# A change to a kernel

A Trainium2 kernel in raw Bass. Each change is traced through the code before it is run; then its result is given, and at the end why.

## The inputs

From the reference program:

~~~python
kernel_name = 'mk_decoder_preln_d1_seqx_r4_af5c03'
~~~

The reference program's inputs, by name, type and shape:

~~~text
x: float32 [8, 256, 512]
ctx_2048: float32 [8, 256, 512]
L0_attn_Wq: float32 [512, 512]
L0_attn_Wkv: float32 [512, 512]
L0_attn_Wo: float32 [512, 512]
L0_attn_bo: float32 [512]
L0_xattn_ssm_kernel: float32 [32, 512]
L0_xattn_D: float32 [32]
L0_ffn_gate_w: float32 [64, 512]
L0_ffn_e_bias: float32 [64]
L0_ffn_w1: float32 [64, 256, 512]
L0_ffn_w2: float32 [64, 512, 256]
L0_ffn_shared_up_w: float32 [1024, 512]
L0_ffn_shared_down_w: float32 [512, 1024]
~~~

## The kernel

This version passes the check below. Parts that the changes do not touch are left out, as marked.

~~~python
import numpy as np
from contextlib import ExitStack
import concourse.bass as bass
from concourse import mybir
P = 128
B, S, D = 8, 256, 512
T = B * S
NT = T // P
DC = D // P
H, KVH, HD = 16, 8, 32
NEG = -1e9
WIN, GLOB = 128, 64
PAIRS = B // 2
QB = 3
SH, SD = 32, 8
NPAIR = 36
E, K, NG, TKG, CAP, I = 64, 6, 8, 4, 128, 256
SHD = 1024
ROWS = T + P
XW = D + E
EPS = 1e-5
TILES3 = list(range(1, NT, 2)) + list(range(0, NT, 2))
NBANK = 8
class Fills:
    def __init__(self, before, names, times=1):
        self.before, self.at, per = list(before), {}, [0] * NBANK
        for name, bank in names:
            assert name not in self.at, name
            self.at[name] = (bank, per[bank])
            per[bank] += 1
        self.per = per
        self.after = [a + times * b for a, b in zip(before, per)]
    def bank(self, name):
        return self.at[name][0]
    def free(self, name, i=0):
        bank, n = self.at[name]
        return (self.before[bank] + n + 1) + i * self.per[bank]
    def drained(self, name, i=0):
        return self.free(name, i) + 1
    def all_drained(self, bank):
        return self.after[bank] + 1
    def filled(self, name, i=0):
        bank, n = self.at[name]
        return (self.before[bank] + n + 1) + i * self.per[bank]
def program(nc, a, out):
    f32, u32 = mybir.dt.float32, mybir.dt.uint32
    ALU, ACT, AX = mybir.AluOpType, mybir.ActivationFunctionType, mybir.AxisListType
    V, G, A, TE = nc.vector, nc.gpsimd, nc.scalar, nc.tensor
    ds = bass.ds
    toep = nc.dram_tensor("toeplitz_rows", (SH, P + D), f32, kind="Internal").ap()
    xrows = nc.dram_tensor("token_rows", (ROWS, XW), f32, kind="Internal").ap()
    ctx = ExitStack()
    with ctx:
        def sb(name, shape, dt=f32):
            return ctx.enter_context(nc.sbuf_tensor(name, shape, dt))
        def sem(name):
            return ctx.enter_context(nc.semaphore(name))
        X = sb("residual", [P, NT, D])
        QT2 = sb("features_T", [P, DC, T])
        x3T = QT2
        ident = sb("ident", [P, P])
# ... lines 62 to 76 left out
        AREA = 34400
        arena = sb("arena", [P, AREA])
        place = [0]
        def carve(shape, at=None, rows=P):
            n = int(np.prod(shape))
            if at is not None:
                place[0] = at
            v = arena[0:rows, place[0]:place[0] + n]
            place[0] += n
            assert place[0] <= AREA, place[0]
            if len(shape) > 1:
                names = "abcde"[:len(shape)]
                v = v.rearrange(f"p ({' '.join(names)}) -> p {' '.join(names)}",
                                **{c: s for c, s in zip(names, shape)})
            return v
        wq = carve([DC, D], at=0)
        wkv = carve([DC, D])
        wo = carve([DC, D])
# ... lines 95 to 106 left out
        vkey = carve([2, QB, D // 2])
        prob = carve([2, KVH, QB, P])
        pT = carve([KVH, QB, P])
        negmax = carve([2, KVH, QB])
        rowsum = carve([2, KVH, QB])
        rinv = carve([2, KVH, QB])
        inv_s = carve([64])
        asum = carve([4])
        edec = carve([4])
        cgate = carve([3])
        spare = QT2[:].rearrange("p c t -> p (c t)")
        kbd = spare[:, 0:3072].rearrange("p (b c g t) -> p b c g t", b=2, c=2, g=4)
        tq = spare[:, 3072:3072 + 3 * D].rearrange("p (m d) -> p m d", m=3)
        tk = spare[:, 3072 + 3 * D:3072 + 9 * D // 2].rearrange("p (m d) -> p m d", m=3)
        osb = spare[:, 5376:6912].rearrange("p (b q d) -> p b q d", b=2, q=QB)
        oT = carve([2, 4, S])
        NTR = 4
        tring = carve([NTR, D], at=0)
        cring = carve([NTR, DC * B, 12])
        O2 = carve([DC, B, S])
        kvb = carve([NTR, DC * B, NPAIR], at=11904)
# ... lines 128 to 132 left out
        NW = 4
# ... lines 134 to 139 left out
        NX = 4
        x3 = carve([NX, D], at=0)
        W = carve([NT, E], at=9216)
# ... lines 143 to 161 left out
        UE = 8
# ... lines 163 to 169 left out
        ps = ctx.enter_context(nc.psum_tensor("ps", [P, NBANK, 512], f32))
        full = [sem(f"bank{k}_filled") for k in range(NBANK)]
        empt = [sem(f"bank{k}_drained") for k in range(NBANK)]
# ... lines 173 to 184 left out
        asum_ready = sem("asum_ready")
        edec_ready = sem("edec_ready")
        cgate_ready = sem("cgate_ready")
        tq_ready = sem("rope_cos_part_ready")
        rope_ready = sem("rope_ready")
        max_ready = sem("row_max_ready")
        prob_ready = sem("prob_ready")
        stats2_ready = sem("ln2_stats_ready")
        rstd2_ready = sem("ln2_rstd_ready")
        xl2_ready = sem("xl2_ready")
        head_loaded = [sem(f"head_slot{k}_loaded") for k in range(NTR)]
        kv_ready = sem("kv_products_ready")
        qx_ready = sem("q_cyclic_ready")
# ... lines 198 to 226 left out
        turn = [0]
        def rot(*fills):
            for f in fills:
                names.append((f, turn[0] % NBANK))
                turn[0] += 1
        def scores(b, c):
            rot(*[("s", b, c, q) for q in range(QB)])
        def prepared_fills(part):
            rot(*{"xT": [("xT", u) for u in range(4)],
                  "qk": [(f, m) for m in range(3) for f in "qk"],
                  "kqT": [(f, m) for m in range(3) for f in ("kT", "qT")]}[part])
        def pair_fills(more):
# ... lines 239 to 243 left out
            if more:
                prepared_fills("xT")
            rot(*[("pT", 0, 1, q) for q in range(QB)])
            scores(1, 1)
            if more:
                prepared_fills("qk")
            rot(*[("pv", 0, q) for q in range(QB)])
            rot(*[("pT", 1, 0, q) for q in range(QB)])
            rot(*[("pT", 1, 1, q) for q in range(QB)])
            rot(("mean", 0), *[("oT", 0, c) for c in range(2)])
            if more:
                prepared_fills("kqT")
            rot(*[("pv", 1, q) for q in range(QB)])
            rot(("mean", 1), ("wo", 0, 0), *[("oT", 1, c) for c in range(2)])
            rot(("wo", 0, 1), ("wo", 1, 0), ("wo", 1, 1))
        for part in ("xT", "qk", "kqT"):
            prepared_fills(part)
        FA0 = Fills([0] * NBANK, names)
        names = []
        pair_fills(True)
        FA = Fills(FA0.after, names, PAIRS - 1)
        names = []
        pair_fills(False)
        FA1 = Fills(FA.after, names)
        FQ = Fills(FA1.after, [(("x2T", t), 4 + t % 4) for t in range(NT)])
# ... lines 269 to 272 left out
        FC = Fills(FQ.after, names)
# ... lines 274 to 277 left out
        FS = Fills(FC.after, names)
        FE = Fills(FS.after, [(("xgT", s), s % 2) for s in range(UE)] + [(("h", s), 2 + s % 2) for s in range(UE)]
# ... lines 280 to 283 left out
        def _(sp):
# ... lines 285 to 300 left out
            sp.dma_start(toep[:], kpad[:]).then_inc(toep_written, 16)
            sp.wait_ge(full[FA1.bank(("vlo",))], FA1.filled(("vlo",)))
            sp.wait_ge(toep_written, 16)
            toep_v = bass.AP(toep.tensor, 1, [[P + D, SH], [1, P], [1, D]])
# ... lines 305 to 325 left out
        def _(pool):
# ... lines 327 to 333 left out
            G.drain()
            G.affine_select(out=ident[:], in_=ident[:], compare_op=ALU.not_equal, fill=1.0, base=0,
                            pattern=[[-1, P]], channel_multiplier=1).then_inc(consts_ready, 1)
            def ln1_rstd(i):
                pool.wait_ge(stats_ready, i + 1)
                G.tensor_tensor(rstd1[:], rstd1[:], minus_half[:, 0:4], ALU.pow).then_inc(rstd_ready, 1)
            def prepare(F, n, i):
                pool.wait_ge(xln_ready, i * 4 + 4)
                G.tensor_tensor(X[:, ds(i * 4, 4), :], X[:, ds(i * 4, 4), :],
                                bo.unsqueeze(1).broadcast_to((P, 4, D)), ALU.add).then_inc(bo_added, 1)
                for m in range(3):
                    cos = rope[:, min(m, 1), 0, :]
                    for f in "kq":
                        pool.wait_ge(empt[F.bank((f, m))], F.drained((f, m), n))
                    G.tensor_tensor(tk[:, m, :].rearrange("p (h d) -> p h d", d=HD),
                                    ks[:, m, :].rearrange("p (h d) -> p h d", d=HD),
                                    cos.unsqueeze(1).broadcast_to((P, KVH, HD)), ALU.mult)
                    G.tensor_tensor(tq[:, m, :].rearrange("p (h d) -> p h d", d=HD),
                                    qs[:, m, :].rearrange("p (h d) -> p h d", d=HD),
                                    cos.unsqueeze(1).broadcast_to((P, H, HD)), ALU.mult).then_inc(tq_ready, 1)
            ln1_rstd(0)
            pool.wait_ge(tables_loaded, 16 * 4)
            prepare(FA0, 0, 0)
            pool.wait_ge(small_loaded, 32)
            G.tensor_tensor(kpad[:, P:P + 1], kpad[:, P:P + 1], dcol[:], ALU.add).then_inc(pad_ready, 1)
            with pool.Fori(0, PAIRS - 1) as i:
                ln1_rstd(i + 1)
                prepare(FA, i, i + 1)
            def pair_products(s, i):
                pool.wait_ge(head_loaded[s], i * 32 + 32)
                pool.wait_ge(conv_filled[s], i + 1)
                c = cring[:, s, :, :]
                G.tensor_tensor(kvb[:, s, :, 0:32].rearrange("p m (d i) -> p m d i", d=4),
                                c[:, :, 0:SD].unsqueeze(2).broadcast_to((P, DC * B, 4, SD)),
                                bass.AP(c.tensor, c.offset, [list(c.ap[0]), [12, DC * B], [1, 4], [1, SD]]),
                                ALU.mult)
                G.tensor_tensor(kvb[:, s, :, 32:36], c[:, :, 0:4], c[:, :, 4:8], ALU.mult).then_inc(kv_ready, 1)
            def half_sums(s, i):
                pool.wait_ge(conv_used[s], i + 2)
                pv = prodb[:, s % 2, 2 * B:, :, :].rearrange("p m j k -> p (m j) k")
                G.tensor_tensor(halfsum[:, s % 2].rearrange("p m j k -> p (m j) k"), pv[:, :, 0:4], pv[:, :, 4:8],
                                ALU.add).then_inc(half_ready, 1)
# ... lines 376 to 409 left out
            def gather(s):
                pool.indirect_dma_start(xg[:, s, :], None, xrows, bass.IndirectOffsetOnAxis(ap=idxg[:, s:s + 1], axis=0))\
                    .then_inc(xg_loaded[s], 16)
            def scatter(s, i, before):
                pool.wait_ge(y_ready[s % 2], i * (UE // 2) + (s // 2 + 2))
                if before is not None:
                    pool.wait_ge(added, before)
                    pool.sem_inc(scatter_landed, 1)
                pool.indirect_dma_start(out, bass.IndirectOffsetOnAxis(ap=idxs[:, s % 2:s % 2 + 1], axis=0),
                                        ysb[:, s % 2, :], None, compute_op=ALU.add).then_inc(added, 16)
            def scatter_tile(i):
                pool.wait_ge(tile_ready, i + 2)
                pool.wait_ge(added, i * (16 * (UE + 1)) + 16 * UE)
                pool.sem_inc(scatter_landed, 1)
                pool.indirect_dma_start(out, bass.IndirectOffsetOnAxis(ap=idxt[:, 0:1], axis=0),
                                        ytile, None, compute_op=ALU.add).then_inc(added, 16)
# ... lines 426 to 440 left out
        def _(act):
            def load(dst, name, s):
                act.dma_start(dst, a[name]).then_inc(s, 16)
            load(wq, "wq", w_loaded)
            load(wkv, "wkv", w_loaded)
# ... lines 446 to 450 left out
            load(dcol[:], "skip", small_loaded)
            def evacuate(fills, name, i, dst, src, scale=None):
                bank = fills.bank(name)
                act.wait_ge(full[bank], fills.filled(name, i))
                kw = {} if scale is None else {"scale": scale}
                A.activation(dst, src, ACT.Copy, **kw).then_inc(empt[bank], 1)
            def quad(bank, rows=P):
                return ps[0:rows, bank, :].rearrange("p (c t) -> p c t", c=4)
            def exps(b, c, i):
                for q in range(QB):
                    act.wait_ge(max_ready, i * 12 + ((2 * b + c) * QB + q + 1))
                    for k in range(4 * c, 4 * c + 4):
                        ins = A.activation(prob[:, b, k, q, :], prob[:, b, k, q, :], ACT.Exp,
                                           bias=negmax[:, b, k, q:q + 1], scale=1.0,
                                           accum_out=rowsum[:, b, k, q:q + 1])
                    ins.then_inc(prob_ready, 1)
            def probs_T(F, n, b, c):
                for q in (0, 2):
                    name = ("pT", b, c, q)
                    evacuate(F, name, n, pT[:, 4 * c:4 * c + 4, q, :], quad(F.bank(name)))
            def attended_T(F, n, b):
                for c in range(2):
                    name = ("oT", b, c)
                    evacuate(F, name, n,
                             oT[:, b, 2 * c:2 * c + 2, 64:S].rearrange("p r (q t) -> p q r t", q=QB),
                             ps[:, F.bank(name), 0:3 * P].rearrange("p (q r t) -> p q r t", q=QB, r=2))
            def gate_exps(i):
                act.wait_ge(asum_ready, i + 1)
                A.activation(edec, asum, ACT.Exp, scale=-1.0).then_inc(edec_ready, 1)
            def tokens_T(F, n):
                for u in range(4):
                    name = ("xT", u)
                    src = quad(F.bank(name))
                    if u == 2:
                        act.wait_ge(full[F.bank(name)], F.filled(name, n))
                        A.activation(xlnT[:, :, 1, 64:P], src[:, :, 0:64], ACT.Copy)
                        A.activation(xlnT[:, :, 1, 0:64], src[:, :, 64:P], ACT.Copy).then_inc(empt[F.bank(name)], 1)
                    else:
                        evacuate(F, name, n, xlnT[:, :, {0: 0, 1: 2, 3: 3}[u], :], src)
            def lower_v(F, n):
                bank = F.bank(("vlo",))
                act.wait_ge(full[bank], F.filled(("vlo",), n))
                A.activation(vlo, ps[:, bank, :].rearrange("p (b d) -> p b d", b=2), ACT.Copy)
                for b in range(2):
                    rows = slice(64, P) if b == 0 else slice(0, 64)
                    for q in (1, 2):
                        ins = A.activation(vkey[0:64, b, q, :], ps[rows, bank, b * 256:(b + 1) * 256], ACT.Copy)
                ins.then_inc(empt[bank], 1)
            def qk(F, n, i):
                act.wait_ge(cgate_ready, i + 1)
                for m in range(3):
                    evacuate(F, ("q", m), n, qs[:, m, :], ps[:, F.bank(("q", m)), :], scale=cgate[:, m:m + 1])
                    evacuate(F, ("k", m), n, ks[:, m, :], ps[:, F.bank(("k", m)), 0:D // 2])
            def qk_T(F, n):
                bank = F.bank(("kT", 0))
                act.wait_ge(full[bank], F.filled(("kT", 0), n))
                for g in range(4):
                    rows = slice(32 * g, 32 * g + 32)
                    ins = A.activation(kbd[rows, :, :, g, 0:64],
                                       ps[rows, bank, 0:2 * P].rearrange("p (c b t) -> p b c t", c=2, b=2), ACT.Copy)
                ins.then_inc(empt[bank], 1)
                for m in range(3):
                    evacuate(F, ("qT", m), n, qT[:, m, :, :, :].rearrange("p n k t -> p k n t"),
                             quad(F.bank(("qT", m))).rearrange("p k (n t) -> p k n t", n=2))
            def attention(F, n, i, more):
                exps(0, 0, i)
                exps(0, 1, i)
                lower_v(F, n)
                probs_T(F, n, 0, 0)
                if more:
                    tokens_T(F, n)
                probs_T(F, n, 0, 1)
                exps(1, 0, i)
                if more:
                    gate_exps(i + 1)
                exps(1, 1, i)
                if more:
                    qk(F, n, i + 1)
                probs_T(F, n, 1, 0)
                probs_T(F, n, 1, 1)
                attended_T(F, n, 0)
                if more:
                    qk_T(F, n)
                attended_T(F, n, 1)
            tokens_T(FA0, 0)
            gate_exps(0)
            qk(FA0, 0, 0)
            qk_T(FA0, 0)
            with act.Fori(0, PAIRS - 1) as i:
                attention(FA, i, i, True)
# ... lines 541 to 551 left out
            with act.Fori(0, SH // NTR) as i:
                for s in range(NTR):
                    h = i * NTR + s
                    act.wait_ge(conv_used[s], i + 1)
                    A.activation(qx[:, s, :, 0:SD], qv[:, :, ds(h * SD, SD)], ACT.Copy)
                    A.activation(qx[:, s, :, SD:12], qv[:, :, ds(h * SD, 4)], ACT.Copy).then_inc(qx_ready, 1)
            for t in range(0, NT, 2):
                evacuate(FC, ("o", t), 0, oeven[:, t // 2, :], ps[:, FC.bank(("o", t)), :])
# ... lines 560 to 562 left out
            for k in range(2):
                act.wait_ge(full[2 + k], FC.filled(("logit", k)))
                A.activation(t1[:, 8 * k:8 * k + 8, :], ps[:, 2 + k, :].rearrange("p (t e) -> p t e", e=E),
                             ACT.Exp, scale=-1.0).then_inc(empt[2 + k], 1)
            out_v = out[0:T, :].rearrange("(t p) d -> p t d", p=P)
            act.dma_start(out_v[:, NT // 2:, :], X[:, NT // 2:, :]).then_inc(out_written, 16)
            for k in range(NX):
                act.wait_ge(x3_written[k], 16 * (NT // NX))
            for c in range(2):
                for j in range(SHD // P):
                    bank = FS.bank(("up", c, j))
                    act.wait_ge(full[bank], FS.filled(("up", c, j)))
                    A.activation(hid[:, c % 2, j, :], ps[:, bank, :], ACT.Relu).then_inc(empt[bank], 1)
            for c in range(2):
                act.wait_ge(empt[FS.bank(("dn", c, 3))], FS.drained(("dn", c, 3)))
                act.dma_start(out_v[:, 4 * c:4 * c + 4, :], X[:, 4 * c:4 * c + 4, :]).then_inc(out_written, 16)
            with act.Fori(0, E // UE) as i:
                for s in range(UE):
                    evacuate(FE, ("xgT", s), i, xgT[:, s % 2, :, :], quad(FE.bank(("xgT", s))))
                    if s in (2, 4):
                        k = s // 2 - 1
                        if k == 0:
                            act.wait_ge(empt[7], FE.free(("tile_dn",), i))
                        act.wait_ge(full[6], FE.filled(("tile_up", k), i))
                        A.activation(htile[:, 4 * k:4 * k + 4, :].rearrange("p j t -> p (j t)"), ps[:, 6, :], ACT.Relu).then_inc(empt[6], 1)
                    bank = FE.bank(("h", s))
                    act.wait_ge(full[bank], FE.filled(("h", s), i))
                    act.wait_ge(hsq_ready, i * UE + max(s, 1))
                    A.activation(hrel[:, s % 2, :, :].rearrange("p c t -> p (c t)"), ps[:, bank, 0:2 * P], ACT.Relu)\
                     .then_inc(empt[bank], 1)
        @block.vector
        def _(dve):
            def heads(v):
                return v.rearrange("p (h d) -> p h d", d=HD)
            def scores_out(F, n, b, c):
                for q in range(QB + 1):
                    if q < QB:
                        bank = F.bank(("s", b, c, q))
                        dve.wait_ge(full[bank], F.filled(("s", b, c, q), n))
                        V.scalar_tensor_tensor(prob[:, b, 4 * c:4 * c + 4, q, :],
                                               ps[:, bank, :].rearrange("p (g t) -> p g t", g=4),
                                               1.0 / np.sqrt(HD).astype(np.float32).item(),
                                               bias[:, 4 * c:4 * c + 4, q, :],
                                               op0=ALU.mult, op1=ALU.add).then_inc(empt[bank], 1)
                    if q:
                        dve.wait_ge(empt[F.bank(("s", b, c, q - 1))], F.drained(("s", b, c, q - 1), n))
                        V.tensor_reduce(negmax[:, b, 4 * c:4 * c + 4, q - 1], prob[:, b, 4 * c:4 * c + 4, q - 1, :],
                                        axis=AX.X, op=ALU.max, negate=True).then_inc(max_ready, 1)
            def probs_T(F, n, b, c):
                name = ("pT", b, c, 1)
                bank = F.bank(name)
                dve.wait_ge(full[bank], F.filled(name, n))
                V.tensor_copy(pT[:, 4 * c:4 * c + 4, 1, :], ps[:, bank, :].rearrange("p (g t) -> p g t", g=4))\
                 .then_inc(empt[bank], 1)
            def inverse_sums(b, i):
                dve.wait_ge(prob_ready, i * 12 + (2 * b + 2) * QB)
                V.reciprocal(rinv[:, b, :, :], rowsum[:, b, :, :])
                V.drain()
            def attended(F, n, b):
                for q in range(QB):
                    bank = F.bank(("pv", b, q))
                    dve.wait_ge(full[bank], F.filled(("pv", b, q), n))
                    V.tensor_tensor(heads(osb[:, b, q, :]), heads(ps[:, bank, 0:D // 2]),
                                    rinv[:, b, :, q:q + 1].broadcast_to((P, KVH, HD)), ALU.mult)\
                     .then_inc(empt[bank], 1)
            def mean_rows(F, n, b):
                bank = F.bank(("mean", b))
                dve.wait_ge(full[bank], F.filled(("mean", b), n))
                V.tensor_copy(oT[:, b, :, 0:64].rearrange("p (c r) t -> p c r t", c=2),
                              ps[:, bank, 0:P].rearrange("p (c t) -> p c t", c=2).unsqueeze(2)
                              .broadcast_to((P, 2, 2, 64))).then_inc(empt[bank], 1)
            def project(F, n, b, h, i):
                bank = F.bank(("wo", b, h))
                if b == 0 and h == 0:
                    dve.wait_ge(bo_added, i + 1)
                dve.wait_ge(full[bank], F.filled(("wo", b, h), n))
                xt = X[:, ds(i * 4 + (2 * b + h), 1), :].rearrange("p t d -> p (t d)")
                V.tensor_tensor(xt, xt, ps[:, bank, :], ALU.add).then_inc(empt[bank], 1)
            def ln2_stats(F, n, b, h, i):
                bank = F.bank(("wo", b, h))
                dve.wait_ge(empt[bank], F.drained(("wo", b, h), n))
                V.bn_stats(stats[:, ds(i * 4 + (2 * b + h), 1), :].rearrange("p t d -> p (t d)"),
                           X[:, ds(i * 4 + (2 * b + h), 1), :].rearrange("p t d -> p (t d)"))
            def ln1_stats(i):
                dve.wait_ge(x_loaded, i * 16 + 32)
                for u in range(4):
                    V.bn_stats(stats1[:, u, :], X[:, ds(i * 4 + u, 1), :].rearrange("p t d -> p (t d)"))
                V.drain()
                for u in range(4):
                    V.bn_aggr(meanvar1[:, u, :], stats1[:, u, :])
                V.drain()
                V.tensor_scalar(rstd1[:], meanvar1[:, :, 1], EPS, None, ALU.add).then_inc(stats_ready, 1)
            def ln1(i):
                dve.wait_ge(rstd_ready, i + 1)
                for u in range(4):
                    V.tensor_scalar(xln[:, u, :], X[:, ds(i * 4 + u, 1), :].rearrange("p t d -> p (t d)"),
                                    meanvar1[:, u, 0:1], rstd1[:, u:u + 1], ALU.subtract, ALU.mult)\
                     .then_inc(xln_ready, 1)
            def gate_sums():
                V.drain()
                V.tensor_reduce(asum, xln, axis=AX.X, op=ALU.add, apply_absolute_value=True).then_inc(asum_ready, 1)
            def query_gate(i):
                dve.wait_ge(edec_ready, i + 1)
                V.tensor_scalar(edec, edec, 1.0, None, ALU.add)
                V.drain()
                V.reciprocal(cgate[0:64, 0:1], edec[64:P, 0:1])
                V.reciprocal(cgate[64:P, 0:1], edec[64:P, 2:3])
                V.reciprocal(cgate[:, 1:2], edec[:, 1:2])
                V.reciprocal(cgate[:, 2:3], edec[:, 3:4]).then_inc(cgate_ready, 1)
            def upper_v(F, n):
                bank = F.bank(("vhi",))
                dve.wait_ge(full[bank], F.filled(("vhi",), n))
                v = ps[:, bank, :].rearrange("p (b d) -> p b d", b=2)
                V.tensor_copy(vkey[:, :, 0, :], v)
                V.tensor_copy(vkey[64:P, :, 1, :], v[64:P])
                V.tensor_copy(vkey[64:P, :, 2, :], v[0:64]).then_inc(empt[bank], 1)
            def rotate(F, n, m, i):
                sin = rope[:, min(m, 1), 1, :]
                for f in "kq":
                    dve.wait_ge(empt[F.bank((f, m))], F.drained((f, m), n))
                for src, dst, heads_of in ((ks, kr, KVH), (qs, qr, H)):
                    for lo, hi in ((0, 16), (16, 0)):
                        V.tensor_tensor(heads(dst[:, m, :])[:, :, lo:lo + 16], heads(src[:, m, :])[:, :, hi:hi + 16],
                                        sin[:, lo:lo + 16].unsqueeze(1).broadcast_to((P, heads_of, 16)), ALU.mult)
                V.drain()
                dve.wait_ge(tq_ready, i * 3 + m + 1)
                V.tensor_tensor(kr[:, m, :], kr[:, m, :], tk[:, m, :], ALU.add)
                V.tensor_tensor(qr[:, m, :], qr[:, m, :], tq[:, m, :], ALU.add).then_inc(rope_ready, 1)
            def upper_keys(F, n):
                for b in range(2):
                    name = ("kT", 1 + b)
                    bank = F.bank(name)
                    dve.wait_ge(full[bank], F.filled(name, n))
                    for g in range(4):
                        rows = slice(32 * g, 32 * g + 32)
                        ins = V.tensor_copy(kbd[rows, b, :, g, 64:192],
                                            ps[rows, bank, 0:2 * P].rearrange("p (c t) -> p c t", c=2))
                    ins.then_inc(empt[bank], 1)
            def attention(F, n, i, more):
                scores_out(F, n, 0, 0)
                scores_out(F, n, 0, 1)
                if more:
                    ln1_stats(i + 1)
                upper_v(F, n)
                if more:
                    ln1(i + 1)
                probs_T(F, n, 0, 0)
                scores_out(F, n, 1, 0)
                if more:
                    gate_sums()
                probs_T(F, n, 0, 1)
                scores_out(F, n, 1, 1)
                inverse_sums(0, i)
                if more:
                    query_gate(i + 1)
                    for m in range(3):
                        rotate(F, n, m, i + 1)
                attended(F, n, 0)
                probs_T(F, n, 1, 0)
                probs_T(F, n, 1, 1)
                mean_rows(F, n, 0)
                if more:
                    upper_keys(F, n)
                inverse_sums(1, i)
                attended(F, n, 1)
                mean_rows(F, n, 1)
                tiles = ((0, 0), (0, 1), (1, 0), (1, 1))
                for k in range(4):
                    project(F, n, *tiles[k], i)
                    if k:
                        ln2_stats(F, n, *tiles[k - 1], i)
                ln2_stats(F, n, 1, 1, i)
# ... lines 735 to 751 left out
            for t in range(NT):
                if t >= 4:
                    dve.wait_ge(full[FQ.bank(("x2T", t - 4))], FQ.filled(("x2T", t - 4)))
                V.tensor_scalar(xl2[:, t % 4, :], X[:, t, :], meanvar[:, t, 0:1], rstd[:, t:t + 1],
                                ALU.subtract, ALU.mult).then_inc(xl2_ready, 1)
# ... lines 757 to 773 left out
            def head_sums(s, i):
                dve.wait_ge(conv_used[s], i + 2)
                o = O2.rearrange("p l b s -> p (l b) s")[:, :, ds((i * NTR + s) * SD, SD)]
                V.tensor_reduce(o[:, 0:2 * B, :], prodb[:, s % 2, 0:2 * B], axis=AX.X, op=ALU.add)
                dve.wait_ge(half_ready, i * NTR + s + 1)
                V.tensor_reduce(o[:, 2 * B:, :], halfsum[:, s % 2], axis=AX.X, op=ALU.add).then_inc(conv_done, 1)
# ... lines 780 to 790 left out
            def ln3_stats(t):
                if t % 2:
                    dve.wait_ge(empt[FC.bank(("o", t))], FC.drained(("o", t)))
                else:
                    dve.wait_ge(even_added, t // 2 + 1)
                V.bn_stats(stats[:, t, :], X[:, t, :])
            def ln3_variances(tiles):
                V.drain()
                for t in tiles:
                    V.bn_aggr(meanvar[:, t, :], stats[:, t, :])
                V.drain()
                g = tiles[0]
                V.tensor_scalar(rstd[:].rearrange("p (k g) -> p g k", g=2)[:, g, :],
                                meanvar[:].rearrange("p (k g) s -> p g k s", g=2)[:, g, :, 1], EPS, None,
                                ALU.add).then_inc(stats3_ready, 1)
# ... lines 806 to 934 left out
            def best_keys(dst, src, rounds=range(CAP // 8)):
                for r in rounds:
                    V.max(dst[:, 8 * r:8 * r + 8], src)
                    V.drain()
                    if r < CAP // 8 - 1:
                        V.match_replace(src, dst[:, 8 * r:8 * r + 8], src, 0.0)
                        V.drain()
            def shared_out(c, j):
                bank = FS.bank(("dn", c, j))
                dve.wait_ge(full[bank], FS.filled(("dn", c, j)))
                V.tensor_tensor(X[:, 4 * c + j, :], X[:, 4 * c + j, :], ps[:, bank, :], ALU.add)\
                 .then_inc(empt[bank], 1)
# ... lines 947 to 971 left out
            def hidden_squared(s, i):
                bank = FE.bank(("h", s))
                dve.wait_ge(empt[bank], FE.drained(("h", s), i))
                V.tensor_tensor(hsq[:, s % 2, :, :], hrel[:, s % 2, :, :], hrel[:, s % 2, :, :], ALU.mult)\
                 .then_inc(hsq_ready, 1)
# ... lines 977 to 1004 left out
        def _(pe):
            def fill(fills, name, i=0):
                bank = fills.bank(name)
                pe.wait_ge(empt[bank], fills.free(name, i))
                return bank
            def wait_drained(F, n, names, then):
                latest = {}
                for name in names:
                    bank, turn = F.at[name]
                    if bank not in latest or turn > F.at[latest[bank]][1]:
                        latest[bank] = name
                for bank, name in latest.items():
                    if bank != F.bank(then):
                        pe.wait_ge(empt[bank], F.drained(name, n))
            def product(out_ap, pairs):
                for n, (lhsT, rhs) in enumerate(pairs):
                    ins = TE.matmul(out_ap, lhsT, rhs, start=(n == 0), stop=(n == len(pairs) - 1))
                return ins
            def probs_T(F, n, b, c, i):
                for q in range(QB):
                    pe.wait_ge(prob_ready, i * 12 + ((2 * b + c) * QB + q + 1))
                    bank = fill(F, ("pT", b, c, q), n)
                    for g in range(4):
                        ins = TE.transpose(ps[:, bank, g * P:(g + 1) * P], prob[:, b, 4 * c + g, q, :], ident[:])
                    ins.then_inc(full[bank], 1)
            def scores(F, n, b, c):
                for q in range(QB):
                    bank = fill(F, ("s", b, c, q), n)
                    m, half = (0, b) if q == 0 else (1 + b, q - 1)
                    keys = (kbd[:, b, c, :, 64:192],
                            kbd[:, b, c, :, :].rearrange("p g (n t) -> p g n t", t=64)[:, :, 0:3:2, :],
                            kbd[:, b, c, :, 0:P])[q]
                    TE.matmul(ps[:, bank, :], qT[:, m, half, 2 * c:2 * c + 2, :], keys, start=True, stop=True)\
                        .then_inc(full[bank], 1)
            def attend(F, n, b):
                wait_drained(F, n, [("pT", b, c, q) for c in range(2) for q in range(QB)], ("pv", b, 0))
                for q in range(QB):
                    bank = fill(F, ("pv", b, q), n)
                    for k in range(KVH):
                        ins = TE.matmul(ps[:, bank, k * HD:(k + 1) * HD], pT[:, k, q, :],
                                        vkey[:, b, q, k * HD:(k + 1) * HD], start=True, stop=True)
                    ins.then_inc(full[bank], 1)
            def mean_rows(F, n, b):
                bank = fill(F, ("mean", b), n)
                for c in range(2):
                    ins = product(ps[:, bank, c * 64:(c + 1) * 64],
                                  [(vlo[:, b, c * P:(c + 1) * P], inv_s), (vkey[:, b, 0, c * P:(c + 1) * P], inv_s)])
                ins.then_inc(full[bank], 1)
            def attended_T(F, n, b):
                wait_drained(F, n, [("pv", b, q) for q in range(QB)], ("oT", b, 0))
                for c in range(2):
                    bank = fill(F, ("oT", b, c), n)
                    for q in range(QB):
                        ins = TE.transpose(ps[:, bank, q * P:(q + 1) * P], osb[:, b, q, c * P:(c + 1) * P], ident[:])
                    ins.then_inc(full[bank], 1)
            def project(F, n, b, h):
                if h == 0:
                    wait_drained(F, n, [("mean", b), ("oT", b, 0), ("oT", b, 1)], ("wo", b, 0))
                bank = fill(F, ("wo", b, h), n)
                product(ps[:, bank, :], [(oT[:, b, k, h * P:(h + 1) * P], wo[:, k, :]) for k in range(4)])\
                    .then_inc(full[bank], 1)
            pe.wait_ge(consts_ready, 1)
            tokens = (lambda c: xlnT[:, c, 0:2, :].rearrange("p u t -> p (u t)")[:, 64:64 + P],
                      lambda c: xlnT[:, c, 2, :], lambda c: xlnT[:, c, 3, :])
            def tokens_in(F, n, i):
                for u in range(4):
                    pe.wait_ge(xln_ready, i * 4 + u + 1)
                    bank = fill(F, ("xT", u), n)
                    for c in range(DC):
                        ins = TE.transpose(ps[:, bank, c * P:(c + 1) * P], xln[:, u, c * P:(c + 1) * P], ident[:])
                    ins.then_inc(full[bank], 1)
            def qk(F, n):
                wait_drained(F, n, [("xT", u) for u in range(4)], ("q", 0))
                for m in range(3):
                    for f, w, width in (("q", wq, D), ("k", wkv, D // 2)):
                        bank = fill(F, (f, m), n)
                        product(ps[:, bank, 0:width], [(tokens[m](c), w[:, c, 0:width]) for c in range(DC)])\
                            .then_inc(full[bank], 1)
            def values(F, n):
                for name, rows in (("vhi", tokens[1:]), ("vlo", [lambda c, b=b: xlnT[:, c, b, :] for b in range(2)])):
                    bank = fill(F, (name,), n)
                    for b in range(2):
                        ins = product(ps[:, bank, b * 256:(b + 1) * 256],
                                      [(rows[b](c), wkv[:, c, D // 2:D]) for c in range(DC)])
                    ins.then_inc(full[bank], 1)
            def qk_T(F, n, i):
                for m in range(3):
                    pe.wait_ge(rope_ready, i * 3 + m + 1)
                    bank = fill(F, ("kT", m), n)
                    for c in range(2):
                        ins = TE.transpose(ps[:, bank, c * P:(c + 1) * P], kr[:, m, c * P:(c + 1) * P], ident[:])
                    ins.then_inc(full[bank], 1)
                    bank = fill(F, ("qT", m), n)
                    for k in range(4):
                        ins = TE.transpose(ps[:, bank, k * P:(k + 1) * P], qr[:, m, k * P:(k + 1) * P], ident[:])
                    ins.then_inc(full[bank], 1)
            def qk_T_out(F, n):
                for m in range(3):
                    for f in ("kT", "qT"):
                        pe.wait_ge(empt[F.bank((f, m))], F.drained((f, m), n))
            def attention(F, n, i, more):
                scores(F, n, 0, 0)
                scores(F, n, 0, 1)
                values(F, n)
                probs_T(F, n, 0, 0, i)
                scores(F, n, 1, 0)
                if more:
                    tokens_in(F, n, i + 1)
                probs_T(F, n, 0, 1, i)
                scores(F, n, 1, 1)
                if more:
                    qk(F, n)
                attend(F, n, 0)
                probs_T(F, n, 1, 0, i)
                probs_T(F, n, 1, 1, i)
                mean_rows(F, n, 0)
                attended_T(F, n, 0)
                if more:
                    qk_T(F, n, i + 1)
                attend(F, n, 1)
                mean_rows(F, n, 1)
                project(F, n, 0, 0)
                attended_T(F, n, 1)
                project(F, n, 0, 1)
                project(F, n, 1, 0)
                project(F, n, 1, 1)
                if more:
                    qk_T_out(F, n)
            tokens_in(FA0, 0, 0)
# ... lines 1134 to 1141 left out
            def convolve(s, i):
                pe.wait_ge(head_loaded[s], i * 32 + 32)
                pe.wait_ge(kv_ready, i * NTR + s + 1)
                pe.wait_ge(conv_used[(s + 2) % NTR], i + (s // 2 + 1))
                for lt in range(DC):
                    ins = product(ps[:, 4 * (s % 2) + lt, 0:B * NPAIR],
                                  [(tring[:, s, (lt - mt) * P:(lt - mt + 1) * P],
                                    kvb[:, s, mt * B:(mt + 1) * B, :].rearrange("p b n -> p (b n)"))
                                   for mt in range(lt + 1)])
                ins.then_inc(conv_filled[s], 1)
# ... lines 1152 to 1177 left out
            def logits(t):
                name = ("x3T", t)
                pe.wait_ge(empt[FC.bank(name)], FC.drained(name))
                bank = fill(FC, ("logit", t // 8))
                ins = product(ps[:, bank, (t % 8) * E:(t % 8 + 1) * E],
                              [(x3T[:, c, t * P:(t + 1) * P], gwT[:, c, :]) for c in range(DC)])
                if t in (NT // 2 - 2, NT - 2):
                    ins.then_inc(full[bank], 1)
# ... lines 1186 to 1195 left out
            def shared_up(c, js):
                for j in js:
                    bank = fill(FS, ("up", c, j))
                    product(ps[:, bank, :], [(suT[:, k, j * P:(j + 1) * P], x3T[:, k, c * 512:(c + 1) * 512])
                                             for k in range(DC)]).then_inc(full[bank], 1)
            def shared_down(c, js):
                pe.wait_ge(hid_ready, (c + 1) * (SHD // P))
                for j in js:
                    bank = fill(FS, ("dn", c, j))
                    product(ps[:, bank, :], [(hid[:, c % 2, k, j * P:(j + 1) * P], sdT[:, k, :])
                                             for k in range(SHD // P)]).then_inc(full[bank], 1)
# ... lines 1207 to 1222 left out
            def tokens_T(s, i):
                pe.wait_ge(xg_loaded[s], i * 16 + 16)
                bank = fill(FE, ("xgT", s), i)
                for c in range(DC):
                    ins = TE.transpose(ps[:, bank, c * P:(c + 1) * P], xg[:, s, c * P:(c + 1) * P], ident[:])
                ins.then_inc(full[bank], 1)
            def hidden(s, i):
                pe.wait_ge(empt[FE.bank(("xgT", s))], FE.drained(("xgT", s), i))
                pe.wait_ge(wexp_loaded[s % NW], i * (16 * UE // NW) + (16 * (s // NW) + 16))
                bank = fill(FE, ("h", s), i)
                for j in range(2):
                    ins = product(ps[:, bank, j * P:(j + 1) * P],
                                  [(wring[:, s % NW, c * I + j * P:c * I + (j + 1) * P], xgT[:, s % 2, c, :])
                                   for c in range(DC)])
                ins.then_inc(full[bank], 1)
            def outputs(s, i):
                pe.wait_ge(hsq_ready, i * UE + (s + 2))
                pe.wait_ge(y_ready[s % 2], i * (UE // 2) + (s // 2 + 1))
                product(ps[:, 4 + s % 2, :], [(hsq[:, s % 2, j, :], wring[:, s % NW, DC * I + j * D:DC * I + (j + 1) * D])
                                              for j in range(2)]).then_inc(y_filled[s], 1)
# ... lines 1243 to 1278 left out
def constants():
# ... lines 1280 to 1297 left out
    tri = np.tile((np.arange(8)[None, :] < np.arange(8)[:, None]).astype(f).reshape(1, 64), (P, 1))
    return rope, bias, tri
def kernel(x, ctx_2048, L0_attn_Wq, L0_attn_Wkv, L0_attn_Wo, L0_attn_bo, L0_xattn_ssm_kernel, L0_xattn_D,
# ... lines 1301 to 1303 left out
    C = np.ascontiguousarray
# ... lines 1305 to 1307 left out
    wo = np.asarray(L0_attn_Wo).reshape(2, 4, 2, HD, D).transpose(0, 2, 1, 3, 4).reshape(D, D)
# ... lines 1309 to 1325 left out
    aps = {n: nc.dram_tensor(n, v.shape, mybir.dt.from_np(v.dtype), kind="ExternalInput").ap()
           for n, v in arrays.items()}
    out = nc.dram_tensor("out", (ROWS, D), mybir.dt.float32, kind="ExternalOutput").ap()
# ... lines 1329 to 1332 left out
~~~

## The check

Each version is built for the chip and then run in the instruction-level simulator with its race detector on. The run must end, and the outputs must be finite and agree with the reference within bounds. A version can fail by a data race, a semaphore race, a deadlock, NaN or inf, wrong values, a read of memory that it has not written, or a refusal by the build. The simulator fills memory that was never written with NaN and refuses most reads of bytes that still belong to an earlier tile.

## Change 1, to the kernel above

~~~diff
--- before.py
+++ after.py
@@ -118,7 +118,6 @@
         kbd = spare[:, 0:3072].rearrange("p (b c g t) -> p b c g t", b=2, c=2, g=4)
         tq = spare[:, 3072:3072 + 3 * D].rearrange("p (m d) -> p m d", m=3)
         tk = spare[:, 3072 + 3 * D:3072 + 9 * D // 2].rearrange("p (m d) -> p m d", m=3)
-        osb = spare[:, 5376:6912].rearrange("p (b q d) -> p b q d", b=2, q=QB)
         oT = carve([2, 4, S])
         NTR = 4
         tring = carve([NTR, D], at=0)
@@ -188,6 +187,8 @@
         tq_ready = sem("rope_cos_part_ready")
         rope_ready = sem("rope_ready")
         max_ready = sem("row_max_ready")
+        inverse_ready = sem("inverse_row_sums_ready")
+        exp_ready = sem("exponentials_ready")
         prob_ready = sem("prob_ready")
         stats2_ready = sem("ln2_stats_ready")
         rstd2_ready = sem("ln2_rstd_ready")
@@ -247,15 +248,14 @@
             scores(1, 1)
             if more:
                 prepared_fills("qk")
-            rot(*[("pv", 0, q) for q in range(QB)])
+            rot(*[("pv", 0, c, q) for c in range(2) for q in range(QB)])
             rot(*[("pT", 1, 0, q) for q in range(QB)])
             rot(*[("pT", 1, 1, q) for q in range(QB)])
-            rot(("mean", 0), *[("oT", 0, c) for c in range(2)])
+            rot(("mean", 0))
             if more:
                 prepared_fills("kqT")
-            rot(*[("pv", 1, q) for q in range(QB)])
-            rot(("mean", 1), ("wo", 0, 0), *[("oT", 1, c) for c in range(2)])
-            rot(("wo", 0, 1), ("wo", 1, 0), ("wo", 1, 1))
+            rot(*[("pv", 1, c, q) for c in range(2) for q in range(QB)])
+            rot(("mean", 1), *[("wo", b, h) for b in range(2) for h in range(2)])
         for part in ("xT", "qk", "kqT"):
             prepared_fills(part)
         FA0 = Fills([0] * NBANK, names)
@@ -337,10 +337,11 @@
             def ln1_rstd(i):
                 pool.wait_ge(stats_ready, i + 1)
                 G.tensor_tensor(rstd1[:], rstd1[:], minus_half[:, 0:4], ALU.pow).then_inc(rstd_ready, 1)
-            def prepare(F, n, i):
+            def add_bias(i):
                 pool.wait_ge(xln_ready, i * 4 + 4)
                 G.tensor_tensor(X[:, ds(i * 4, 4), :], X[:, ds(i * 4, 4), :],
                                 bo.unsqueeze(1).broadcast_to((P, 4, D)), ALU.add).then_inc(bo_added, 1)
+            def rotate(F, n):
                 for m in range(3):
                     cos = rope[:, min(m, 1), 0, :]
                     for f in "kq":
@@ -351,14 +352,31 @@
                     G.tensor_tensor(tq[:, m, :].rearrange("p (h d) -> p h d", d=HD),
                                     qs[:, m, :].rearrange("p (h d) -> p h d", d=HD),
                                     cos.unsqueeze(1).broadcast_to((P, H, HD)), ALU.mult).then_inc(tq_ready, 1)
+            def softmax(b, c, i):
+                pool.wait_ge(inverse_ready, i * 4 + (2 * b + c + 1))
+                for q in range(QB):
+                    e = prob[:, b, 4 * c:4 * c + 4, q, :]
+                    G.tensor_tensor(e, e, rinv[:, b, 4 * c:4 * c + 4, q:q + 1].broadcast_to((P, 4, P)), ALU.mult)\
+                     .then_inc(prob_ready, 1)
+            def attention(F, n, i, more):
+                softmax(0, 0, i)
+                softmax(0, 1, i)
+                if more:
+                    ln1_rstd(i + 1)
+                softmax(1, 0, i)
+                softmax(1, 1, i)
+                if more:
+                    rotate(F, n)
+                    add_bias(i + 1)
             ln1_rstd(0)
             pool.wait_ge(tables_loaded, 16 * 4)
-            prepare(FA0, 0, 0)
+            rotate(FA0, 0)
+            add_bias(0)
             pool.wait_ge(small_loaded, 32)
             G.tensor_tensor(kpad[:, P:P + 1], kpad[:, P:P + 1], dcol[:], ALU.add).then_inc(pad_ready, 1)
             with pool.Fori(0, PAIRS - 1) as i:
-                ln1_rstd(i + 1)
-                prepare(FA, i, i + 1)
+                attention(FA, i, i, True)
+            attention(FA1, 0, PAIRS - 1, False)
             def pair_products(s, i):
                 pool.wait_ge(head_loaded[s], i * 32 + 32)
                 pool.wait_ge(conv_filled[s], i + 1)
@@ -463,17 +481,21 @@
                         ins = A.activation(prob[:, b, k, q, :], prob[:, b, k, q, :], ACT.Exp,
                                            bias=negmax[:, b, k, q:q + 1], scale=1.0,
                                            accum_out=rowsum[:, b, k, q:q + 1])
-                    ins.then_inc(prob_ready, 1)
+                    ins.then_inc(exp_ready, 1)
             def probs_T(F, n, b, c):
                 for q in (0, 2):
                     name = ("pT", b, c, q)
                     evacuate(F, name, n, pT[:, 4 * c:4 * c + 4, q, :], quad(F.bank(name)))
-            def attended_T(F, n, b):
-                for c in range(2):
-                    name = ("oT", b, c)
-                    evacuate(F, name, n,
-                             oT[:, b, 2 * c:2 * c + 2, 64:S].rearrange("p r (q t) -> p q r t", q=QB),
-                             ps[:, F.bank(name), 0:3 * P].rearrange("p (q r t) -> p q r t", q=QB, r=2))
+            def attended(F, n, b):
+                for q in range(QB):
+                    name = ("pv", b, 0, q)
+                    bank = F.bank(name)
+                    act.wait_ge(full[bank], F.filled(name, n))
+                    for g in range(4):
+                        rows = slice(32 * g, 32 * g + 32)
+                        ins = A.activation(oT[rows, b, 0:2, 64 * (q + 1):64 * (q + 2)],
+                                           ps[rows, bank, g * P:(g + 1) * P].rearrange("p (r t) -> p r t", r=2), ACT.Copy)
+                    ins.then_inc(empt[bank], 1)
             def gate_exps(i):
                 act.wait_ge(asum_ready, i + 1)
                 A.activation(edec, asum, ACT.Exp, scale=-1.0).then_inc(edec_ready, 1)
@@ -528,10 +550,10 @@
                     qk(F, n, i + 1)
                 probs_T(F, n, 1, 0)
                 probs_T(F, n, 1, 1)
-                attended_T(F, n, 0)
+                attended(F, n, 0)
                 if more:
                     qk_T(F, n)
-                attended_T(F, n, 1)
+                attended(F, n, 1)
             tokens_T(FA0, 0)
             gate_exps(0)
             qk(FA0, 0, 0)
@@ -614,17 +636,19 @@
                 dve.wait_ge(full[bank], F.filled(name, n))
                 V.tensor_copy(pT[:, 4 * c:4 * c + 4, 1, :], ps[:, bank, :].rearrange("p (g t) -> p g t", g=4))\
                  .then_inc(empt[bank], 1)
-            def inverse_sums(b, i):
-                dve.wait_ge(prob_ready, i * 12 + (2 * b + 2) * QB)
-                V.reciprocal(rinv[:, b, :, :], rowsum[:, b, :, :])
-                V.drain()
+            def inverse_sums(b, c, i):
+                dve.wait_ge(exp_ready, i * 12 + (2 * b + c + 1) * QB)
+                V.reciprocal(rinv[:, b, 4 * c:4 * c + 4, :], rowsum[:, b, 4 * c:4 * c + 4, :]).then_inc(inverse_ready, 1)
             def attended(F, n, b):
                 for q in range(QB):
-                    bank = F.bank(("pv", b, q))
-                    dve.wait_ge(full[bank], F.filled(("pv", b, q), n))
-                    V.tensor_tensor(heads(osb[:, b, q, :]), heads(ps[:, bank, 0:D // 2]),
-                                    rinv[:, b, :, q:q + 1].broadcast_to((P, KVH, HD)), ALU.mult)\
-                     .then_inc(empt[bank], 1)
+                    name = ("pv", b, 1, q)
+                    bank = F.bank(name)
+                    dve.wait_ge(full[bank], F.filled(name, n))
+                    for g in range(4):
+                        rows = slice(32 * g, 32 * g + 32)
+                        ins = V.tensor_copy(oT[rows, b, 2:4, 64 * (q + 1):64 * (q + 2)],
+                                            ps[rows, bank, g * P:(g + 1) * P].rearrange("p (r t) -> p r t", r=2))
+                    ins.then_inc(empt[bank], 1)
             def mean_rows(F, n, b):
                 bank = F.bank(("mean", b))
                 dve.wait_ge(full[bank], F.filled(("mean", b), n))
@@ -701,8 +725,10 @@
             def attention(F, n, i, more):
                 scores_out(F, n, 0, 0)
                 scores_out(F, n, 0, 1)
+                inverse_sums(0, 0, i)
                 if more:
                     ln1_stats(i + 1)
+                inverse_sums(0, 1, i)
                 upper_v(F, n)
                 if more:
                     ln1(i + 1)
@@ -712,7 +738,8 @@
                     gate_sums()
                 probs_T(F, n, 0, 1)
                 scores_out(F, n, 1, 1)
-                inverse_sums(0, i)
+                inverse_sums(1, 0, i)
+                inverse_sums(1, 1, i)
                 if more:
                     query_gate(i + 1)
                     for m in range(3):
@@ -723,7 +750,6 @@
                 mean_rows(F, n, 0)
                 if more:
                     upper_keys(F, n)
-                inverse_sums(1, i)
                 attended(F, n, 1)
                 mean_rows(F, n, 1)
                 tiles = ((0, 0), (0, 1), (1, 0), (1, 1))
@@ -1037,29 +1063,21 @@
                     TE.matmul(ps[:, bank, :], qT[:, m, half, 2 * c:2 * c + 2, :], keys, start=True, stop=True)\
                         .then_inc(full[bank], 1)
             def attend(F, n, b):
-                wait_drained(F, n, [("pT", b, c, q) for c in range(2) for q in range(QB)], ("pv", b, 0))
-                for q in range(QB):
-                    bank = fill(F, ("pv", b, q), n)
-                    for k in range(KVH):
-                        ins = TE.matmul(ps[:, bank, k * HD:(k + 1) * HD], pT[:, k, q, :],
-                                        vkey[:, b, q, k * HD:(k + 1) * HD], start=True, stop=True)
-                    ins.then_inc(full[bank], 1)
+                for c in range(2):
+                    wait_drained(F, n, [("pT", b, c, q) for q in range(QB)], ("pv", b, c, 0))
+                    for q in range(QB):
+                        bank = fill(F, ("pv", b, c, q), n)
+                        TE.matmul(ps[:, bank, :], vkey[:, b, q, c * P:(c + 1) * P], pT[:, 4 * c:4 * c + 4, q, :],
+                                  start=True, stop=True).then_inc(full[bank], 1)
             def mean_rows(F, n, b):
                 bank = fill(F, ("mean", b), n)
                 for c in range(2):
                     ins = product(ps[:, bank, c * 64:(c + 1) * 64],
                                   [(vlo[:, b, c * P:(c + 1) * P], inv_s), (vkey[:, b, 0, c * P:(c + 1) * P], inv_s)])
                 ins.then_inc(full[bank], 1)
-            def attended_T(F, n, b):
-                wait_drained(F, n, [("pv", b, q) for q in range(QB)], ("oT", b, 0))
-                for c in range(2):
-                    bank = fill(F, ("oT", b, c), n)
-                    for q in range(QB):
-                        ins = TE.transpose(ps[:, bank, q * P:(q + 1) * P], osb[:, b, q, c * P:(c + 1) * P], ident[:])
-                    ins.then_inc(full[bank], 1)
             def project(F, n, b, h):
                 if h == 0:
-                    wait_drained(F, n, [("mean", b), ("oT", b, 0), ("oT", b, 1)], ("wo", b, 0))
+                    wait_drained(F, n, [("mean", b)] + [("pv", b, c, q) for c in range(2) for q in range(QB)], ("wo", b, 0))
                 bank = fill(F, ("wo", b, h), n)
                 product(ps[:, bank, :], [(oT[:, b, k, h * P:(h + 1) * P], wo[:, k, :]) for k in range(4)])\
                     .then_inc(full[bank], 1)
@@ -1118,13 +1136,11 @@
                 probs_T(F, n, 1, 0, i)
                 probs_T(F, n, 1, 1, i)
                 mean_rows(F, n, 0)
-                attended_T(F, n, 0)
                 if more:
                     qk_T(F, n, i + 1)
                 attend(F, n, 1)
                 mean_rows(F, n, 1)
                 project(F, n, 0, 0)
-                attended_T(F, n, 1)
                 project(F, n, 0, 1)
                 project(F, n, 1, 0)
                 project(F, n, 1, 1)
~~~

### Trace

1. The diff, hunk by hunk.
 - `osb` (spare 5376:6912) is removed.
 - Semaphores `inverse_ready` and `exp_ready` are new.
 - `pair_fills`: "pv" grows from 3 to 6 names per b, keyed (b, c, q). "oT" goes, and mean/wo are regrouped.
 - Pool: `prepare` is split into `rotate` and `add_bias`. `softmax` multiplies `prob` by `rinv` in place and increments `prob_ready`. A Pool `attention` is added.
 - ACT: exps increment `exp_ready`. `attended_T` becomes `attended`, which reads ("pv", b, 0, q) and writes `oT[rows, b, 0:2, ...]`.
 - DVE: `inverse_sums(b, c, i)` replaces the per-b form and its drain. `attended` takes ("pv", b, 1, q). The call places move.
 - PE: `attend` issues one wide matmul per (c, q). `attended_T` is gone. `project` waits on pv names.

2. `osb` removal. It was a view of `spare`, not a `carve`, so no arena offset moves. `tk` still ends at 3072+2304 = 5376. No printed line still reads `osb`. Closed.

3. Does the wide matmul give the same numbers? `vkey[:, b, q, c*P:(c+1)*P]` is K=128 keys by M=128 (4 heads times 32). `pT[:, 4*c:4*c+4, q, :]` is 4*128 = 512 columns, one full 2 KiB bank. Head g's result is rows 32g..32g+31, columns g*P..(g+1)*P, and both `attended` functions copy exactly these blocks. The query index in a block is (r t), because `qT[:, m, half, 2*c:2*c+2, :]` is the stationary operand of the scores. Destination k = 2c+r and token 64(q+1)+t equal the old `64:S` split as (q t). The off-diagonal products are finite and unread. Partition starts are 0/32/64/96. Values agree.

4. Softmax chain. Exps make 3 increments per (b, c), 12 per pair. DVE waits `i * 12 + (2 * b + c + 1) * QB`, which is 3, 6, 9, 12 for pair 0 and 36+12 = 48 for pair 3. `inverse_ready` makes 4 per pair, and Pool waits i*4+1..4. Pool then makes 3 `prob_ready` increments per (b, c), matching PE's `i * 12 + ((2*b+c)*QB + q + 1)`. Both Pool operands are SBUF, so the rule against GpSimd touching PSUM is not met.

5. Can DVE overwrite `rinv` or ACT `rowsum` for pair i+1 too early? The new scores come from PE after `probs_T(1,1,i)`, which waited for `prob_ready` 12(i+1). That count needs the last softmax, and so every reciprocal, of pair i. The removed `V.drain()` protected a DVE read of `rinv` in the old `attended`. That read is gone, and Pool now waits on the reciprocal's own increment. Closed.

6. `add_bias` after `rotate` on Pool: `project` at pair i waits for `bo_added` i+1, met in the previous pair's pass or in the prelude. `tq_ready` still comes m by m. The next `ln1_rstd` needs only `stats_ready`. No cycle is found there.

7. Fill order against PE order. After qk, PE runs attend(0) with c=0 q=0,1,2, then c=1 q=0,1,2, then probs_T(1,0), probs_T(1,1), mean(0), qk_T, attend(1), mean(1), wo 00, 01, 10, 11. The `rot` calls list the same order. Per-bank numbering therefore agrees with program order. Part of `pair_fills` is left out, ahead of these lines. It can only shift all banks by a constant, which does not change distances between later names.

8. Bank distances. `rot` gives `turn[0] % NBANK` with NBANK = 8. Let pv(0,0,0) take bank x. Then:
 - pv(0,0,1) x+1, pv(0,0,2) x+2
 - pv(0,1,0) x+3, pv(0,1,1) x+4, pv(0,1,2) x+5
 - pT(1,0,0) x+6, pT(1,0,1) x+7, pT(1,0,2) x+8 = x
 - pT(1,1,0) x+1, pT(1,1,1) x+2, pT(1,1,2) x+3

 If the hidden lines follow PE's order from bank 0 after FA0's 16 fills, x = 6 in the loop. Question: who drains pv(0,0,0) before pT(1,0,2) needs its bank?

9. PE side. `probs_T(F, n, 1, 0, i)` at q=2 calls `fill(F, ("pT", 1, 0, 2), n)`, which does `pe.wait_ge(empt[bank], fills.free(name, i))`. Its target is one above pv(0,0,0)'s own free count, so it equals `drained(("pv",0,0,0))`. PE stops there until that drain.

10. Drain side. DVE's `attended` uses `name = ("pv", b, 1, q)` only, so it never drains c=0. ACT's `attended` uses `("pv", b, 0, q)` and is the sole drainer. ACT's program order in `attention` is `probs_T(F, n, 1, 0)`, `probs_T(F, n, 1, 1)`, `attended(F, n, 0)`. ACT's `probs_T` loops `for q in (0, 2)`, and at q=2 `evacuate` does `act.wait_ge(full[bank], fills.filled(name, i))` for pT(1,0,2).

11. The cycle: ACT waits for the fill of pT(1,0,2). PE waits for empt[x] from pv(0,0,0). That increment is in ACT's `attended(F, n, 0)`, behind ACT's own wait. Could an earlier count on `full[x]` satisfy ACT? `filled` for pT(1,0,2) is one more than for pv(0,0,0), the previous occupant, and only PE's fill raises it. Could another increment on `empt[x]` help PE? Each fill has one drain and no other fill uses the bank in between. Neither escape exists.

12. Did the old layout avoid this? It had three pv names, all drained by DVE's `attended(F, n, 0)` before DVE's probs_T(1,0). The old distance from pv(0,0) to the ninth name was pT(1,1,2), and ACT did not own the drain. The difference is real.

13. Does execution reach this point? In loop pair 0, DVE's inverse_sums(0,0) and (0,1) wait only on exps already fed by `max_ready`. `ln1_rstd(1)` on Pool follows softmax(0,1), whose inverse precedes `ln1` on DVE. The xT, pT01, s11 and qk banks are drained by instructions ahead of any blocked one. pv0's six banks are held by s11 q1, q2 and by q0, k0, q1, k1, which DVE and ACT drain. PE thus reaches pT(1,0,2) with all earlier waits met.

14. Remaining places, briefly. pT(1,1,0) and pT(1,1,1) share banks with pv(0,0,1) and pv(0,0,2), also ACT-drained, a second instance of the same fault. pT(1,1,2) shares with pv(0,1,0), drained by DVE's `attended`, which precedes DVE's probs_T. In `wait_drained` for attend, the skipped `then` bank is covered by `fill` (if the hidden lines follow PE's order, FA1's pv(0,1,0) sits on bank 3 right after pT(0,1,1)). The `project` skips also hold.

15. Weighing. The data path, the counts and the race orderings hold in the printed lines. The ACT/PE cycle over one bank is independent of timing and occurs in the first loop pair. No earlier race or refusal was found, so the forecast is that the kernel stops making progress there.

Verdict before the run: it deadlocks (chance of passing: 3 in 100).

### Result

The version deadlocked.

~~~text
DeadlockException: Deadlock detected!
simulate(): machine quiescent with 20 timeline(s) still parked — deadlock:
  core 0 I-119: parked on SemWait { wait: SyncWait { sync_type: semaphore, id: 103, ant_name: Some("bank3_filled"), wait_mode: sem_ge_imm, wait_value: Some(27), wait_reg: None }, receive_overhead_ns: 0 }
  core 0 I-1718: parked on SemWait { wait: SyncWait { sync_type: semaphore, id: 100, ant_name: Some("bank0_filled"), wait_mode: sem_ge_reg, wait_value: None, wait_reg: Some("DVE_tmp_1715") }, receive_overhead_ns: 7 }
  core 0 I-3269: parked on SemWait { wait: SyncWait { sync_type: semaphore, id: 114, ant_name: Some("bank6_drained"), wait_mode: sem_ge_reg, wait_value: None, wait_reg: Some("PE_tmp_3250") }, receive_overhead_ns: 29 }
  core 0 I-377: parked on SemWait { wait: SyncWait { sync_type: semaphore, id: 134, ant_name: Some("inverse_row_sums_ready"), wait_mode: sem_ge_reg, wait_value: None, wait_reg: Some("Pool_tmp_374") }, receive_overhead_ns: 35 }
[cut]
~~~

## Trying a fix

Step 11 found this cycle. Bank 6 holds pv(0,0,0), matching PE's park on `bank6_drained`; DVE's `bank0_filled` is pT(1,1,1). ACT's own line is cut. ACT must drain `("pv", 0, 0, q)` before its pT(1,...) waits, as DVE already does; the same move cures step 14's instance.

~~~diff
--- before.py
+++ after.py
@@ -549,7 +549,7 @@
                 if more:
                     qk(F, n, i + 1)
+                attended(F, n, 0)
                 probs_T(F, n, 1, 0)
                 probs_T(F, n, 1, 1)
-                attended(F, n, 0)
                 if more:
                     qk_T(F, n)
~~~

ACT's order now matches PE's fill order, pv(0) before pT(1,0), in the loop and in the last pair. The pv(0) fills need only drains by `scores_out(1,1)`, `probs_T(0,1)` and `qk`, all earlier, so no new cycle arises. No count, name or bank changes. The writes to `oT` still wait for a fill that follows the previous pair's projections. A race in left-out lines, which the deadlock hid, is the remaining risk; success is likely. Chance of passing: 88 in 100.

The patched version passed the check.

The pass confirms that moving `attended(F, n, 0)` cures the cycle; the patched version was not run on a chip. Bank 6 for pv(0,0,0) rests on left-out lines. The forecast's "need only drains" is false: `attend` also waits for `probs_T(0,0)`, and the last pair for `scores_out(1,0)`. The try's "before its pT(1,...) waits" is stricter than needed: ACT's wait for pT(1,0,0) could stay ahead of the pv drains, since that fill comes before pT(1,0,2) and its bank is none of the six that pv(0) uses. Giving DVE the c=0 drains, ahead of its `probs_T(F, n, 1, 0)`, would also break this cycle (not run).

## Why change 1 failed

The deciding rule comes from the code: a fill waits for the previous occupant's drain, so the drainer must not wait first for that fill or a later one. Before the change DVE drained every pv bank and ran `attended(F, n, 0)` ahead of its `probs_T(F, n, 1, 0)` and `probs_T(F, n, 1, 1)`. The Trainium skill's page "Debugging Trainium Hangs" names unsatisfiable semaphore waits as a cause, so a chip would hang too (not run).

The trace in hindsight. The forecast was right, and step 11 decided it. Step 8's x = 6 rested on the left-out lines of `pair_fills`; the run's message supports it. Step 13's question whether execution reaches this point is answered by PE's park on `bank6_drained` together with the pass after one moved line; the message does not print the count PE waits for. The second instance in step 14, pT(1,1,0) and pT(1,1,1) behind pv(0,0,1) and pv(0,0,2), is gone in the patched version, since the one moved line drains all three c=0 banks first.

To carry over. When a change adds fills to a rotating set of PSUM banks or moves a drain to another engine, find for each fill the previous occupant of its bank. Then check that the engine draining that occupant does so before it waits, directly or through another engine, for the new fill or any later one.
